# A change to a kernel

A Trainium2 kernel in raw Bass. Each change is traced through the code before it is run; then its result is given, and at the end why.

## The kernel

This version passes the check below. Parts that the changes do not touch are left out, as marked.

~~~python
from contextlib import ExitStack
import concourse.bass as bass
from concourse import mybir
F32 = mybir.dt.float32
F32R = mybir.dt.float32r
BF16 = mybir.dt.bfloat16
I32 = mybir.dt.int32
U8 = mybir.dt.uint8
ALU = mybir.AluOpType
ACT = mybir.ActivationFunctionType
AX = mybir.AxisListType
P = 128
GT = 4
GW = GT * P
TOP_K = 8
CAP = 128
EPS = 1e-5
NEG = -3.0e38
WIN = 8
SOFTPLUS_CAP = 40.0
def wait(eng, sem, value):
    if not isinstance(value, int) or value > 0:
        eng.wait_ge(sem, value)
def run_passes(eng, n, body):
    body(0)
    if n > 2:
        with eng.Fori(1, n - 1) as i:
            body(i)
    if n > 1:
        body(n - 1)
def known(step):
    return isinstance(step, int)
def row_stats(dve, src, stats, mv):
    for j in range(GT):
        dve.bn_stats(stats[:, j, :], src[:, j, :])
    dve.drain()
    for j in range(GT):
        dve.bn_aggr(mv[:, j, 0:2], stats[:, j, :])
    dve.drain()
    return dve.tensor_scalar(mv[:, :, 2], mv[:, :, 1], EPS, None, ALU.add)
def rstd_of(pool, mv, minus_half, rstd):
    return pool.tensor_tensor(rstd[:, :], mv[:, :, 2], minus_half[:, :], ALU.pow)
def normalise(dve, src, xn, mv, rstd):
    for j in range(GT):
        last = dve.tensor_scalar(xn[:, j, :], src[:, j, :], mv[:, j, 0:1], rstd[:, j:j + 1],
                                 ALU.subtract, ALU.mult)
    return last
class Router:
    def __init__(self, sb, tag, E):
        self.logits = sb(tag + "logits", [P, GT, E], F32)
        self.top8 = sb(tag + "top8", [P, GT, TOP_K], F32)
        self.rest = sb(tag + "rest", [P, GT, E], F32)
        self.shifted = sb(tag + "shifted", [P, GT, E], F32)
        self.expd = sb(tag + "expd", [P, GT, E], F32)
        self.mask = sb(tag + "mask", [P, GT, E], F32)
        self.chosen = sb(tag + "chosen", [P, GT, E], BF16)
        self.total = sb(tag + "total", [P, GT], F32)
        self.table = sb(tag + "table", [P, GT, E + 2], F32)
    @staticmethod
    def flat(t):
        return t[:, :, :].rearrange("p j e -> p (j e)")
    def pick(self, dve, E):
# ... lines 63 to 73 left out
    def keep_stats(self, dve, E, mv, rstd):
        dve.tensor_copy(self.table[:, :, E], mv[:, :, 0])
        dve.tensor_copy(self.table[:, :, E + 1], rstd[:, :])
# ... lines 77 to 87 left out
def build_program(nc, x, moe_w, gate_t, w_in, w_out, w_x, w_dt, conv_w, conv_b, b_dt, out):
    B, L, D = x.shape
    T = B * L
    E = gate_t.shape[2]
    KD = D // P
    MC = w_out.shape[1]
    DI = MC * P
    R = w_dt.shape[0]
    IN = (moe_w.shape[2] // (2 * KD + D // P)) if D == 512 else 0
    KI = IN // P
    NG = L // GW
    STEPS = B * NG
    TAPS = conv_w.shape[2]
    PAST = TAPS - 1
    assert B == 2 and E == 64 and 4 * R == P and GT * E <= 512 and D == 512
    assert moe_w.shape[2] == 2 * KD * IN + KI * D
    x_rows = x.rearrange("b l d -> (b l) d")
    out_rows = out.rearrange("b l d -> (b l) d")
    x1 = nc.dram_tensor("x1", [T, D], F32, kind="Internal").ap()
    x2 = nc.dram_tensor("x2", [T, D], F32, kind="Internal").ap()
    tab1 = nc.dram_tensor("tab1", [T, E + 2], F32, kind="Internal").ap()
    tab2 = nc.dram_tensor("tab2", [T, E + 2], F32, kind="Internal").ap()
    def group(rows, b, i):
        g = rows.rearrange("(b g j p) n -> b g p j n", b=B, j=GT, p=P)
        if known(i):
            return g[b, i]
        return g[b, bass.ds(i, 1)].rearrange("g p j n -> p (g j) n")
    with ExitStack() as top:
        def top_sb(name, shape, dt):
            return top.enter_context(nc.sbuf_tensor(name, shape, dt))
        ident = top_sb("ident", [P, P], F32)
        minus_half = top_sb("minus_half", [P, GT], F32)
        win_bits = top_sb("win_bits", [P, P // WIN], BF16)
        gate_sb = top_sb("gate_sb", [P, KD, E], F32)
        windows = top_sb("windows", [P, L // WIN], F32)
        slot_token = top_sb("slot_token", [P, E], I32)
        constants(nc, ident, win_bits, minus_half, gate_sb, gate_t)
        first_routing(nc, top, x_rows, x1, tab1, group, NG, KD, E, D, ident, win_bits, minus_half, gate_sb, windows)
        with WeightRing(nc, moe_w, KD * IN, KI * D, "a") as ring:
            find_slots(nc, T, L, E, ident, windows, slot_token, ring, "a")
            experts(nc, x_rows, tab1, x1, ring, T, E, D, KD, IN, KI, ident, slot_token, "a")
        mixer(nc, x1, x2, out_rows, tab2, group, NG, KD, MC, R, PAST, E, D, L, w_in, w_out, w_x, w_dt,
              conv_w, conv_b, b_dt, ident, win_bits, minus_half, gate_sb, windows)
        with WeightRing(nc, moe_w, KD * IN, KI * D, "b") as ring:
            find_slots(nc, T, L, E, ident, windows, slot_token, ring, "b")
            experts(nc, x2, tab2, out_rows, ring, T, E, D, KD, IN, KI, ident, slot_token, "b")
def constants(nc, ident, win_bits, minus_half, gate_sb, gate_t):
    with ExitStack() as ctx:
        made = ctx.enter_context(nc.semaphore("ident_made"))
        loaded = ctx.enter_context(nc.semaphore("gate_loaded"))
        block = ctx.enter_context(nc.Block())
        @block.gpsimd
        def _(pool):
            pool.memset(ident[:, :], 0.0).then_inc(made, 1)
            pool.memset(win_bits[:, :], 0.0).then_inc(made, 1)
            pool.wait_ge(made, 2)
            pool.affine_select(out=ident[:, :], in_=ident[:, :], compare_op=ALU.not_equal, fill=1.0,
                               base=0, pattern=[[-1, P]], channel_multiplier=1).then_inc(made, 1)
            pool.memset(minus_half[:, :], -0.5).then_inc(made, 1)
            for t in range(WIN):
                pool.wait_ge(made, 4 + t)
                pool.affine_select(out=win_bits[:, :], in_=win_bits[:, :], compare_op=ALU.not_equal,
                                   fill=float(2 ** (WIN - 1 - t)), base=-t,
                                   pattern=[[-WIN, P // WIN]], channel_multiplier=1).then_inc(made, 1)
            pool.wait_ge(made, 4 + WIN)
        @block.sync
        def _(sp):
            sp.dma_start(gate_sb[:, :, :], gate_t).then_inc(loaded, 16)
            sp.wait_ge(loaded, 16)
def first_routing(nc, top, x_rows, x1, tab1, group, NG, KD, E, D, ident, win_bits, minus_half, gate_sb, windows):
    STEPS = 2 * NG
    with ExitStack() as ctx:
        def sb(name, shape, dt):
            return ctx.enter_context(nc.sbuf_tensor("r_" + name, shape, dt))
        def psum(name):
            return ctx.enter_context(nc.psum_tensor("r_" + name, [P, 512], F32))
        def sem(name):
            return ctx.enter_context(nc.semaphore("r_" + name))
        X = [sb(f"x{b}", [P, GT, D], F32) for b in range(2)]
        XN = [sb(f"xn{b}", [P, GT, D], F32) for b in range(2)]
        XT = [sb(f"xt{b}", [P, KD, GW], F32) for b in range(2)]
# ... lines 169 to 192 left out
        block = ctx.enter_context(nc.Block())
        def each(eng, body):
            def one_pass(i):
                for b in range(2):
                    body(i * 2 + b, i, b)
            run_passes(eng, NG, one_pass)
            one_pass(NG)
        def early(s):
            return known(s) and s < 2
        def over(s):
            return known(s) and s >= STEPS
        @block.sync
        def _(sp):
            for b in range(2):
                sp.dma_start(X[b][:, :, :], group(x_rows, b, 0)).then_inc(x_in[b], 16)
            def one_pass(i):
                for b in range(2):
                    sp.wait_ge(x_in[b], i * 16 + 16)
                    sp.dma_start(group(x1, b, i), X[b][:, :, :]).then_inc(x1_out[b], 16)
                if known(i) and i == NG - 1:
                    return
                for b in range(2):
                    sp.wait_ge(xn_made, (i * 2 + b + 1) * GT)
                    sp.wait_ge(x1_out[b], i * 16 + 16)
                    sp.dma_start(X[b][:, :, :], group(x_rows, b, i + 1)).then_inc(x_in[b], 16)
            run_passes(sp, NG, one_pass)
            for b in range(2):
                sp.wait_ge(x1_out[b], 16 * NG)
        @block.vector
        def _(dve):
            def body(s, i, b):
                r = rt[b]
                if not early(s):
                    dve.wait_ge(logits_done, s - 1)
                    dve.tensor_copy(r.flat(r.logits), logit_ps[b][:, 0:GT * E])\
                       .then_inc(logits_read, 1)
                    dve.drain()
                    wait(dve, table_out[b], (i - 1) * 16)
                    r.keep_stats(dve, E, mv[b], rstd[b])
                    r.pick(dve, E).then_inc(chosen_made, 1)
                if not over(s):
                    dve.wait_ge(x_in[b], i * 16 + 16)
                    row_stats(dve, X[b], stats, mv[b])
                    dve.tensor_scalar(neg_mean[b][:, :], mv[b][:, :, 0], -1.0, None, ALU.mult)\
                       .then_inc(var_made, 1)
                    dve.drain()
                if not early(s):
                    dve.wait_ge(exp_made, s - 1)
                    r.weigh(dve, E).then_inc(table_made, 1)
                    dve.wait_ge(chosen_turned, s - 1)
                    h = slice(64 * b, 64 * b + 64)
                    dve.tensor_copy(windows[h, bass.ds((i - 1) * (GW // WIN), GW // WIN)],
                                    chosen_ps[b][h, 0:GW // WIN])
            each(dve, body)
        @block.scalar
        def _(act):
            def body(s, i, b):
                if not early(s):
                    act.wait_ge(chosen_made, s - 1)
                    act.activation(rt[b].flat(rt[b].expd), rt[b].flat(rt[b].shifted), ACT.Exp)\
                       .then_inc(exp_made, 1)
                if over(s):
                    return
                act.wait_ge(shift_made, s + 1)
                for j in range(GT + 1):
                    if j < GT:
                        act.activation(XN[b][:, j, :], X[b][:, j, :], ACT.Identity,
                                       bias=shift[b][:, j:j + 1], scale=rstd[b][:, j:j + 1])\
                           .then_inc(xn_made, 1)
                    if j >= 1:
                        t = j - 1
                        act.wait_ge(turned, s * GT + t + 1)
                        act.activation(XT[b][:, :, t * P:(t + 1) * P],
                                       turn_ps[t % 2][:, :].rearrange("p (k t) -> p k t", k=KD),
                                       ACT.Copy).then_inc(xt_made, 1)
            each(act, body)
        @block.tensor
        def _(pe):
            def body(s, i, b):
                if not early(s):
                    pe.wait_ge(chosen_made, s - 1)
                    turn_mask(pe, chosen_ps[b], rt[b], win_bits, b).then_inc(chosen_turned, 1)
                if over(s):
                    return
                for j in range(GT + 1):
                    if j < GT:
                        pe.wait_ge(xn_made, s * GT + j + 1)
                        wait(pe, xt_made, s * GT + j - 1)
                        for k in range(KD):
                            mm = pe.transpose(turn_ps[j % 2][:, k * P:(k + 1) * P],
                                              XN[b][:, j, k * P:(k + 1) * P], ident[:, :])
                        mm.then_inc(turned, 1)
                    if j == 1 and not early(s):
                        pe.wait_ge(logits_read, s - 1)
                    if j >= 1:
                        pe.wait_ge(xt_made, s * GT + j)
                        mm = tile_logits(pe, logit_ps[b], XT[b], gate_sb, KD, E, j - 1)
                mm.then_inc(logits_done, 1)
            each(pe, body)
        @block.gpsimd
        def _(pool):
            def body(s, i, b):
                if not over(s):
                    pool.wait_ge(var_made, s + 1)
                    rstd_of(pool, mv[b], minus_half, rstd[b]).then_inc(rstd_made, 1)
                    pool.wait_ge(rstd_made, s + 1)
                    pool.tensor_tensor(shift[b][:, :], neg_mean[b][:, :], rstd[b][:, :], ALU.mult)\
                        .then_inc(shift_made, 1)
                if not early(s):
                    pool.wait_ge(table_made, s - 1)
                    pool.dma_start(group(tab1, b, i - 1), rt[b].table[:, :, :])\
                        .then_inc(table_out[b], 16)
            each(pool, body)
            for b in range(2):
                pool.wait_ge(table_out[b], 16 * NG)
def logits(pe, bank, xt, gate_sb, KD, E):
    for j in range(GT):
        mm = tile_logits(pe, bank, xt, gate_sb, KD, E, j)
    return mm
def tile_logits(pe, bank, xt, gate_sb, KD, E, j):
    for k in range(KD):
        mm = pe.matmul(bank[:, j * E:(j + 1) * E], xt[:, k, j * P:(j + 1) * P], gate_sb[:, k, :],
                       start=(k == 0), stop=(k == KD - 1))
    return mm
def turn_mask(pe, bank, router, win_bits, b):
    n = P // WIN
    for j in range(GT):
        mm = pe.matmul(bank[64 * b:64 * b + 64, j * n:(j + 1) * n], router.chosen[:, j, :],
                       win_bits[:, :], start=True, stop=True)
    return mm
RING = 4
class WeightRing(ExitStack):
    def __init__(self, nc, moe_w, GU, DN, tag):
        super().__init__()
        self.moe_w = moe_w
        self.parts = ((0, GU), (GU, GU), (2 * GU, DN))
        self.W = [self.enter_context(nc.sbuf_tensor(f"m{tag}_w{k}", [P, 2 * GU + DN], F32))
                  for k in range(RING)]
        self.landed = [[self.enter_context(nc.semaphore(f"m{tag}_{name}_in{k}")) for k in range(RING)]
                       for name in ("gate", "up", "down")]
    def load(self, sp, e, k, part):
        at, n = self.parts[part]
        rows = self.moe_w[e] if known(e) else \
            self.moe_w[bass.ds(e, 1)].rearrange("a p n -> p (a n)")
        sp.dma_start(self.W[k][:, at:at + n], rows[:, at:at + n]).then_inc(self.landed[part][k], 16)
def find_slots(nc, T, L, E, ident, windows, slot_token, ring, tag):
    LW, NW = L // WIN, T // WIN
    bits = 2 ** WIN
    flag = 2 * bits * NW
    assert LW >= CAP and 2 * flag <= 2 ** 24 and NW & (NW - 1) == 0
    with ExitStack() as ctx:
        def sb(name, shape, dt):
            return ctx.enter_context(nc.sbuf_tensor(f"f{tag}_{name}", shape, dt))
        def sem(name):
            return ctx.enter_context(nc.semaphore(f"f{tag}_{name}"))
# ... lines 348 to 355 left out
        keys = sb("keys", [P, CAP, WIN], F32)
        best = sb("best", [P, CAP], F32)
        both = sb("both", [E, 2 * CAP], F32)
        final = sb("final", [E, CAP], F32)
        raised = sb("raised", [P, E], F32)
        turned_ps = ctx.enter_context(nc.psum_tensor(f"f{tag}_turned", [P, E], F32))
        numbered = sem("numbered")
        final_made = sem("final_made")
        final_turned = sem("final_turned")
        block = ctx.enter_context(nc.Block())
        @block.sync
        def _(sp):
            for k in range(RING):
                for part in range(3):
                    ring.load(sp, k, k, part)
        @block.gpsimd
        def _(pool):
            for b in range(2):
                pool.iota(number[64 * b:64 * b + 64, :], [[-bits, LW]], base=bits * (NW - b * LW),
                          channel_multiplier=0).then_inc(numbered, 1)
            pool.wait_ge(numbered, 2)
            pool.iota(back[:, :], [[-1, WIN]], base=0, channel_multiplier=0).then_inc(numbered, 1)
        @block.vector
        def _(dve):
            def take(keys, best, n):
                for r in range(n // TOP_K):
                    eight = best[:, r * TOP_K:(r + 1) * TOP_K]
                    rest = keys[:, r * TOP_K:]
                    dve.max(eight, rest)
                    dve.drain()
                    dve.match_replace(rest, eight, rest, 0.0)
                    dve.drain()
            dve.tensor_scalar(flags[:, :], windows[:, :], 0.0, float(flag), ALU.is_gt, ALU.mult)
            dve.wait_ge(numbered, 3)
            dve.scalar_tensor_tensor(out=win_keys[:, :], in0=windows[:, :], scalar=1.0,
                                     in1=number[:, :], op0=ALU.mult, op1=ALU.add)
            dve.drain()
            dve.tensor_tensor(win_keys[:, :], win_keys[:, :], flags[:, :], ALU.add)
            dve.drain()
            take(win_keys[:, :], best_win[:, :], CAP)
            dve.tensor_copy(packed[:, :], best_win[:, :])
            dve.drain()
            shift = WIN - (WIN.bit_length() - 1)
            dve.tensor_scalar(first[:, :], packed[:, :], shift, 2 * T - WIN,
                              ALU.logical_shift_right, ALU.bitwise_and)
            for t in range(WIN):
                dve.tensor_scalar(bit[:, :, t], packed[:, :], WIN - 1 - t, 1,
                                  ALU.logical_shift_right, ALU.bitwise_and)
            dve.drain()
            for t in range(WIN):
                dve.scalar_tensor_tensor(out=keys[:, :, t], in0=bit[:, :, t], scalar=float(T),
                                         in1=first[:, :], op0=ALU.mult, op1=ALU.add)
            dve.drain()
            dve.tensor_tensor(keys[:, :, :], keys[:, :, :],
                              back[:, :].rearrange("p (a t) -> p a t", a=1)
                              .broadcast_to([P, CAP, WIN]), ALU.add)
            dve.drain()
            take(keys[:, :, :].rearrange("p c t -> p (c t)"), best[:, :], CAP)
            for b in range(2):
                dve.tensor_copy(both[:, b * CAP:(b + 1) * CAP], best[64 * b:64 * b + 64, :])
            dve.drain()
            take(both[:, :], final[:, :], CAP)
            dve.drain().then_inc(final_made, 1)
            dve.wait_ge(final_turned, 1)
            dve.tensor_scalar(raised[:, :], turned_ps[:, :], float(T), float(T), ALU.is_gt, ALU.mult)
            dve.drain()
            dve.tensor_tensor(raised[:, :], raised[:, :], turned_ps[:, :], ALU.subtract)
            dve.drain()
            dve.tensor_scalar(slot_token[:, :], raised[:, :], float(T), None, ALU.add)
        @block.tensor
        def _(pe):
            pe.wait_ge(final_made, 1)
            pe.transpose(turned_ps[:, :], final[:, :], ident[0:E, 0:E]).then_inc(final_turned, 1)
def experts(nc, src, table, dst, ring, T, E, D, KD, IN, KI, ident, slot_token, tag):
    GU = KD * IN
    with ExitStack() as ctx:
        def sb(name, shape, dt):
            return ctx.enter_context(nc.sbuf_tensor(f"m{tag}_{name}", shape, dt))
        def psum(name, n):
            return ctx.enter_context(nc.psum_tensor(f"m{tag}_{name}", [P, n], F32))
        def sem(name):
            return ctx.enter_context(nc.semaphore(f"m{tag}_{name}"))
        W = ring.W
        XG = [sb(f"xg{k}", [P, D], F32) for k in range(RING)]
# ... lines 440 to 444 left out
        XN = [sb(f"xn{k}", [P, D], F32) for k in range(2)]
        XT = [sb(f"xt{k}", [P, KD, P], F32) for k in range(2)]
# ... lines 447 to 474 left out
        block = ctx.enter_context(nc.Block())
        def each(eng, body):
            def one_pass(i):
                for k in range(RING):
                    body(i, k, i * RING + k)
            run_passes(eng, E // RING, one_pass)
        def beyond(e):
            return known(e) and e >= E
        @block.sync
        def _(sp):
            def body(i, k, e):
                if known(i) and i == 0:
                    return
                for part, done in enumerate((gate_done, up_done, down_done)):
                    sp.wait_ge(done, e - RING + 1)
                    ring.load(sp, e, k, part)
            each(sp, body)
        @block.gpsimd
        def _(pool):
            def hold(e, k, which):
                wait(pool, held, 2 * (e - RING) + which + 1)
                at = slice(2 * k + which, 2 * k + which + 1)
                pool.tensor_tensor(mark[:, at], zero[:, :], zero[:, :], ALU.add).then_inc(held, 1)
            def fetch(e, k):
                wait(pool, xn_made, e - RING + 1)
                pool.tensor_copy(fetched[k][:, :], slot_token[:, bass.ds(e, 1)]).then_inc(indexed, 1)
                pool.wait_ge(indexed, e + 1)
                hold(e, k, 0)
                for rows, there, landed in ((XG[k], src, rows_in[k]), (tab[k], table, tab_in[k])):
                    pool.indirect_dma_start(
                        out=rows[:, :], out_offset=None, in_=there,
                        in_offset=bass.IndirectOffsetOnAxis(ap=fetched[k][:, :], axis=0))\
                        .then_inc(landed, 16)
            pool.memset(zero[:, :], 0.0).then_inc(zeroed, 1)
            pool.wait_ge(zeroed, 1)
            for e in range(RING - 1):
                fetch(e, e)
            def body(i, k, e):
                pool.tensor_copy(stored[k][:, :], slot_token[:, bass.ds(e, 1)]).then_inc(stored_made, 1)
                if not beyond(e + RING - 1):
                    fetch(e + RING - 1, (k + RING - 1) % RING)
                pool.wait_ge(stored_made, e + 1)
                wait(pool, added, e * 16)
                pool.wait_ge(result_made, e + 1)
                hold(e, k, 1)
                pool.indirect_dma_start(
                    out=dst, out_offset=bass.IndirectOffsetOnAxis(ap=stored[k][:, :], axis=0),
                    in_=result[k % 2][:, :], in_offset=None, compute_op=ALU.add).then_inc(added, 16)
            each(pool, body)
            pool.wait_ge(added, 16 * E)
        @block.vector
        def _(dve):
            def norm(i, e, k):
                dve.wait_ge(rows_in[k], i * 16 + 16)
                wait(dve, x_turned, e - 1)
                dve.wait_ge(tab_in[k], i * 16 + 16)
                dve.tensor_scalar(XN[k % 2][:, :], XG[k][:, :], tab[k][:, E:E + 1],
                                  tab[k][:, E + 1:E + 2], ALU.subtract, ALU.mult).then_inc(xn_made, 1)
            def mul(e, k):
                dve.wait_ge(act_made, e + 1)
                dve.wait_ge(up_done, e + 1)
                dve.tensor_tensor(gu[k % 2][:, :], act_g[k % 2][:, :], up_ps[:, :], ALU.mult)\
                   .then_inc(gu_made, 1)
            norm(0, 0, 0)
            norm(0, 1, 1)
            mul(0, 0)
            def body(i, k, e):
                if not beyond(e + 2):
                    norm(i + (k + 2) // RING, e + 2, (k + 2) % RING)
                if not beyond(e + 1):
                    mul(e + 1, k + 1)
                dve.wait_ge(down_done, e + 1)
                wait(dve, added, (e - 1) * 16)
                dve.tensor_scalar(result[k % 2][:, :], down_ps[k % 2][:, :],
                                  tab[k][:, bass.ds(e, 1)], None, ALU.mult).then_inc(result_made, 1)
            each(dve, body)
        @block.scalar
        def _(act):
            def copy_xt(e, k):
                act.wait_ge(x_turned, e + 1)
                act.activation(XT[k % 2][:, :, :].rearrange("p k c -> p (k c)"), x_ps[:, :], ACT.Copy)\
                   .then_inc(xt_made, 1)
            def silu(e, k):
                act.wait_ge(gate_done, e + 1)
                act.activation(act_g[k % 2][:, :], gate_ps[:, :], ACT.Silu).then_inc(act_made, 1)
            copy_xt(0, 0)
            silu(0, 0)
            copy_xt(1, 1)
            def body(i, k, e):
                if not beyond(e + 1):
                    silu(e + 1, k + 1)
                act.wait_ge(gu_turned, e + 1)
                act.activation(guT[k % 2][:, :, :].rearrange("p k c -> p (k c)"), gu_ps[:, :], ACT.Copy)\
                   .then_inc(guT_made, 1)
                if not beyond(e + 2):
                    copy_xt(e + 2, k)
            each(act, body)
        @block.tensor
        def _(pe):
            def turn_x(e, k):
                pe.wait_ge(xn_made, e + 1)
                for c in range(KD):
                    mm = pe.transpose(x_ps[:, c * P:(c + 1) * P], XN[k % 2][:, c * P:(c + 1) * P],
                                      ident[:, :])
                mm.then_inc(x_turned, 1)
            def project(bank, k, part):
                w = W[k % RING]
                for c in range(KD):
                    at = part * GU + c * IN
                    mm = pe.matmul(bank[:, :], XT[k % 2][:, c, :], w[:, at:at + IN],
                                   start=(c == 0), stop=(c == KD - 1))
                return mm
            def gate(i, e, k):
                pe.wait_ge(gate_in[k % RING], i * 16 + 16)
                pe.wait_ge(xt_made, e + 1)
                wait(pe, act_made, e)
                project(gate_ps, k, 0).then_inc(gate_done, 1)
            def up(i, e, k):
                pe.wait_ge(up_in[k % RING], i * 16 + 16)
                project(up_ps, k, 1).then_inc(up_done, 1)
            turn_x(0, 0)
            gate(0, 0, 0)
            up(0, 0, 0)
            turn_x(1, 1)
            def body(i, k, e):
                if not beyond(e + 1):
                    gate(i + (k + 1) // RING, e + 1, k + 1)
                pe.wait_ge(gu_made, e + 1)
                for c in range(KI):
                    mm = pe.transpose(gu_ps[:, c * P:(c + 1) * P], gu[k % 2][:, c * P:(c + 1) * P],
                                      ident[:, :])
                mm.then_inc(gu_turned, 1)
                if not beyond(e + 1):
                    up(i + (k + 1) // RING, e + 1, k + 1)
                if not beyond(e + 2):
                    turn_x(e + 2, k)
                pe.wait_ge(guT_made, e + 1)
                pe.wait_ge(down_in[k], i * 16 + 16)
                wait(pe, result_made, e - 1)
                for c in range(KI):
                    at = 2 * GU + c * D
                    mm = pe.matmul(down_ps[k % 2][:, :], guT[k % 2][:, c, :], W[k][:, at:at + D],
                                   start=(c == 0), stop=(c == KI - 1))
                mm.then_inc(down_done, 1)
            each(pe, body)
def mixer(nc, x1, x2, out_rows, tab2, group, NG, KD, MC, R, PAST, E, D, L, w_in, w_out, w_x, w_dt,
          conv_w, conv_b, b_dt, ident, win_bits, minus_half, gate_sb, windows):
    STEPS = 2 * NG
    DI = MC * P
    XT_TURNS = (1, 3, 4, 5)
    assert len(XT_TURNS) == KD
    with ExitStack() as ctx:
        def sb(name, shape, dt):
            return ctx.enter_context(nc.sbuf_tensor("c_" + name, shape, dt))
        def psum(name):
            return ctx.enter_context(nc.psum_tensor("c_" + name, [P, GW], F32))
        def sem(name):
            return ctx.enter_context(nc.semaphore("c_" + name))
        w_in_hi = sb("w_in_hi", [P, KD, 2 * DI], F32R)
        w_in_lo = sb("w_in_lo", [P, KD, 2 * DI], F32R)
        w_out_hi = sb("w_out_hi", [P, MC, D], F32R)
        w_out_lo = sb("w_out_lo", [P, MC, D], F32R)
        w_x_hi = sb("w_x_hi", [P, MC, P], F32R)
        w_x_lo = sb("w_x_lo", [P, MC, P], F32R)
        w_dt_parts = sb("w_dt_parts", [P, DI], F32R)
        taps = sb("taps", [P, MC, PAST + 1], F32)
        conv_bias = sb("conv_bias", [P, MC], F32)
        dt_bias = sb("dt_bias", [P, MC], F32)
        X = [sb(f"x{b}", [P, GT, D], F32) for b in range(2)]
        XN = sb("xn", [P, GT, D], F32)
        xt_hi = sb("xt_hi", [P, KD, GW], F32R)
        xt_lo = sb("xt_lo", [P, KD, GW], F32R)
        x2t = sb("x2t", [P, KD, GW], F32)
        gated = sb("gated", [P, MC, GW], F32)
# ... lines 649 to 654 left out
        dt_parts = sb("dt_parts", [P, GW], F32R)
        past = [sb(f"past{b}", [P, MC, PAST], F32) for b in range(2)]
        stats = sb("stats", [P, GT, 6], F32)
        mv, mv2 = (sb(f"mv{n}", [P, GT, 3], F32) for n in (1, 2))
        rstd, rstd2 = (sb(f"rstd{n}", [P, GT], F32) for n in (1, 2))
        router = Router(sb, "rt_", E)
        x_in = [sem(f"x_in{b}") for b in range(2)]
        with ExitStack() as prep:
            flat = "p k n -> p (k n)"
            half = MC // 2
            assert 2 * DI == GT * D and half * D == GT * D and half * GW == GT * D
            stage = [XN[:, :, :].rearrange(flat), x2t[:, :, :].rearrange(flat)]
            stage += [gated[:, h * half:(h + 1) * half, :].rearrange(flat) for h in range(2)]
            S = len(stage)
            landed = [prep.enter_context(nc.semaphore(f"p_landed{k}")) for k in range(S)]
            small_in = prep.enter_context(nc.semaphore("p_small_in"))
            hi_made = prep.enter_context(nc.semaphore("p_hi_made"))
            lo_made = prep.enter_context(nc.semaphore("p_lo_made"))
            block = prep.enter_context(nc.Block())
            pieces = [(slice(0, 2 * DI), w_in[:, k, :], stage[k % S],
                       w_in_hi[:, k, :], w_in_lo[:, k, :]) for k in range(KD)]
            pieces += [(slice(0, half * D), w_out[:, h * half:(h + 1) * half, :].rearrange(flat),
                        stage[(KD + h) % S],
                        w_out_hi[:, h * half:(h + 1) * half, :].rearrange(flat),
                        w_out_lo[:, h * half:(h + 1) * half, :].rearrange(flat)) for h in range(2)]
            four = "p m (c r) -> p m c r"
            pieces += [(slice(0, MC * R), w_x.rearrange("p m r -> p (m r)"),
                        stage[len(pieces) % S][:, 0:MC * R]
                        .rearrange("p (m a r) -> p m a r", m=MC, a=1).broadcast_to([P, MC, 4, R]),
                        w_x_hi[:, :, :].rearrange(four, c=4), w_x_lo[:, :, :].rearrange(four, c=4))]
            N = len(pieces)
            dt_stage, dt_turn = stage[N % S], N // S
            @block.sync
            def _(sp):
                for n, (cols, src, _, _, _) in enumerate(pieces):
                    wait(sp, lo_made, n - S + 1)
                    sp.dma_start(stage[n % S][:, cols], src).then_inc(landed[n % S], 16)
                sp.wait_ge(lo_made, N - S + 1)
                for c in range(4):
                    sp.dma_start(dt_stage[c * R:(c + 1) * R, 0:DI], w_dt)\
                      .then_inc(landed[N % S], 16)
                for dst, src in ((taps, conv_w), (conv_bias, conv_b), (dt_bias, b_dt)):
                    sp.dma_start(dst[:], src).then_inc(small_in, 16)
                for b in range(2):
                    sp.dma_start(X[b][:, :, :], group(x1, b, 0)).then_inc(x_in[b], 16)
                sp.wait_ge(small_in, 48)
            @block.scalar
            def _(act):
                for n, (_, _, whole, hi, _) in enumerate(pieces):
                    act.wait_ge(landed[n % S], 16 * (n // S + 1))
                    act.activation(hi, whole, ACT.Copy).then_inc(hi_made, 1)
                act.wait_ge(landed[N % S], 16 * (dt_turn + 4))
                act.activation(w_dt_parts[:, :], dt_stage[:, 0:DI], ACT.Copy).then_inc(hi_made, 1)
            @block.vector
            def _(dve):
                for b in range(2):
                    dve.memset(past[b][:, :, :], 0.0)
                for n, (_, _, whole, hi, lo) in enumerate(pieces):
                    dve.wait_ge(hi_made, n + 1)
                    dve.tensor_tensor(lo, whole, hi, ALU.subtract).then_inc(lo_made, 1)
                dve.wait_ge(hi_made, N + 1)
                low = slice(2 * R, 4 * R)
                dve.tensor_tensor(w_dt_parts[low, :], dt_stage[low, 0:DI], w_dt_parts[low, :],
                                  ALU.subtract)
        chunk_ps = [psum(f"chunk{k}") for k in range(2)]
        dt_ps = psum("dt")
        v_ps = [dt_ps] + chunk_ps
        turn_ps = psum("turn")
        out_ps = [psum(f"out{j}") for j in range(GT)]
        var_made = sem("var_made")
        rstd_made = sem("rstd_made")
        xn_made = sem("xn_made")
        res_made = sem("res_made")
# ... lines 728 to 766 left out
        block = ctx.enter_context(nc.Block())
        def each(eng, body):
            def one_pass(i):
                for b in range(2):
                    body(i * 2 + b, i, b)
            run_passes(eng, NG, one_pass)
            body(STEPS, NG, 0)
        def first(s):
            return known(s) and s == 0
        def early(s):
            return known(s) and s < 2
        def over(s):
            return known(s) and s >= STEPS
        def before(i, b):
            return (i, 0) if b == 1 else (i - 1, 1)
        @block.sync
        def _(sp):
            def body(s, i, b):
                if not first(s):
                    pi, pb = before(i, b)
                    if not over(s + 1):
                        sp.wait_ge(xn2_made, s)
                        sp.wait_ge(x2_out[pb], pi * 32 + 32)
                        sp.dma_start(X[pb][:, :, :], group(x1, pb, pi + 1)).then_inc(x_in[pb], 16)
            each(sp, body)
            for b in range(2):
                sp.wait_ge(x2_out[b], 32 * NG)
            sp.wait_ge(table_out, 16 * STEPS)
        def norm1(dve, s, i, b):
            dve.wait_ge(x_in[b], i * 16 + 16)
            row_stats(dve, X[b], stats, mv).then_inc(var_made, 1)
            dve.drain()
            dve.wait_ge(rstd_made, s + 1)
            normalise(dve, X[b], XN, mv, rstd).then_inc(xn_made, 1)
        def low_xt(dve, s, k):
            dve.wait_ge(xt_hi_made, s * KD + k + 1)
            dve.tensor_tensor(xt_lo[:, k, :], turn_ps[:, :], xt_hi[:, k, :], ALU.subtract)\
               .then_inc(xt_made, 1)
        @block.vector
        def _(dve):
# ... lines 807 to 809 left out
            def take_past(c, m, b):
                wait(dve, conv_made, c - 1)
                dve.tensor_copy(xs[m % 2][:, 0:PAST], past[b][:, m, :]).then_inc(past_in, 1)
            def convolve(c, m, b):
                t = temp[m % 2][:, :]
# ... lines 815 to 825 left out
            def cap(v, m):
                dve.wait_ge(v_done, v + 1)
                if m >= 4:
                    dve.wait_ge(y_made, v - 3)
                dve.tensor_scalar(chain[m % 4][:, :], v_ps[m % 3][:, :], dt_bias[:, m:m + 1],
                                  SOFTPLUS_CAP, ALU.add, ALU.min).then_inc(v_capped, 1)
            def softplus(v, m):
# ... lines 833 to 837 left out
                dve.wait_ge(gate_made, v + 1)
                dve.tensor_tensor(gated[:, m, :], gated[:, m, :], t, ALU.mult).then_inc(y_made, 1)
            def read_logits(s):
                dve.wait_ge(logits_done, s)
                dve.tensor_copy(router.flat(router.logits), turn_ps[:, 0:GT * E])\
                   .then_inc(logits_read, 1)
            def keep_mask(s, i, b):
                dve.wait_ge(chosen_turned, s + 1)
                h = slice(64 * b, 64 * b + 64)
                dve.tensor_copy(windows[h, bass.ds(i * (GW // WIN), GW // WIN)],
                                turn_ps[h, 0:GW // WIN]).then_inc(chosen_read, 1)
            for m in range(2):
                take_past(m, m, 0)
            def body(s, i, b):
                pi, pb = before(i, b)
                if not first(s):
                    dve.wait_ge(out_done, s * MC)
                    for j in range(GT):
                        last = dve.tensor_tensor(X[pb][:, j, :], X[pb][:, j, :], out_ps[j][:, :], ALU.add)
                    last.then_inc(x2_made, 1)
                    dve.drain()
                    row_stats(dve, X[pb], stats, mv2).then_inc(var2_made, 1)
# ... lines 860 to 918 left out
            def high_xt(s, k):
                act.wait_ge(turned, s * KD + k + 1)
                act.activation(xt_hi[:, k, :], turn_ps[:, :], ACT.Copy).then_inc(xt_hi_made, 1)
            def copy_x2t(s, k):
                act.wait_ge(turned2, (s - 1) * KD + k + 1)
                act.activation(x2t[:, k, :], turn_ps[:, :], ACT.Copy).then_inc(x2t_made, 1)
# ... lines 925 to 933 left out
            def high_y(v, m):
                act.wait_ge(y_made, v + 1)
                if m >= 2:
                    act.wait_ge(out_done, v - 1)
                act.activation(half_hi[m % 2][:, :], gated[:, m, :], ACT.Copy).then_inc(y_hi_made, 1)
# ... lines 939 to 974 left out
                def exps():
                    act.wait_ge(chosen_made, s)
                    act.activation(router.flat(router.expd), router.flat(router.shifted), ACT.Exp)\
                       .then_inc(exps_made, 1)
# ... lines 979 to 999 left out
        def _(pool):
            pool.wait_ge(var_made, 1)
            rstd_of(pool, mv, minus_half, rstd).then_inc(rstd_made, 1)
            pool.wait_ge(xn_made, 1)
            pool.tensor_tensor(X[0][:, :, :], X[0][:, :, :], XN[:, :, :], ALU.add).then_inc(res_made, 1)
            def store_table(s, pi, pb):
                pool.wait_ge(table_made, s)
                pool.dma_start(group(tab2, pb, pi), router.table[:, :, :]).then_inc(table_out, 16)
            def body(s, i, b):
                pi, pb = before(i, b)
                def low_xc(m):
                    pool.wait_ge(xc_hi_made, s * MC + m + 1)
                    pool.tensor_tensor(half_lo[m % 2][:, :], gated[:, m, :], half_hi[m % 2][:, :],
                                       ALU.subtract).then_inc(xc_made, 1)
                def store_x2(rows):
                    pool.dma_start(group(rows, pb, pi), X[pb][:, :, :]).then_inc(x2_out[pb], 16)
                if not first(s):
                    pool.wait_ge(var2_made, s)
                    rstd_of(pool, mv2, minus_half, rstd2).then_inc(rstd2_made, 1)
                if over(s):
                    store_x2(x2)
                    store_x2(out_rows)
                    store_table(s, pi, pb)
                    return
                for m in range(MC):
                    low_xc(m)
                    if not first(s) and m in (2, 3):
                        store_x2((x2, out_rows)[m - 2])
                for m in range(MC):
                    c = s * MC + m
                    pool.wait_ge(z_read, c + 1)
                    pool.wait_ge(xc_made, c + 1)
                    pool.tensor_tensor(gated[:, m, :], gated[:, m, :], silu_z[m % 2][:, :], ALU.mult)\
                        .then_inc(gate_made, 1)
                    if m == 4 and not over(s + 1):
                        pool.wait_ge(var_made, s + 2)
                        rstd_of(pool, mv, minus_half, rstd).then_inc(rstd_made, 1)
                for m in range(MC):
                    v = s * MC + m
                    pool.wait_ge(y_hi_made, v + 1)
                    pool.tensor_tensor(half_lo[m % 2][:, :], gated[:, m, :], half_hi[m % 2][:, :],
                                       ALU.subtract).then_inc(y_parts_made, 1)
                    if not over(s + 1) and m < GT:
                        if m == 0:
                            pool.wait_ge(xn_made, s + 2)
                        n = 1 - b
                        part = pool.tensor_tensor(X[n][:, m, :], X[n][:, m, :], XN[:, m, :], ALU.add)
                        if m == GT - 1:
                            part.then_inc(res_made, 1)
                if not first(s):
                    store_table(s, pi, pb)
            each(pool, body)
        @block.tensor
        def _(pe):
            def three(bank, a, b, start, stop):
                pe.matmul(bank, a[0], b[0], start=start, stop=False)
                pe.matmul(bank, a[0], b[1], start=False, stop=False)
                return pe.matmul(bank, a[1], b[0], start=False, stop=stop)
            def turn(src, k):
                for j in range(GT):
                    mm = pe.transpose(turn_ps[:, j * P:(j + 1) * P], src[:, j, k * P:(k + 1) * P],
                                      ident[:, :])
                return mm
# ... lines 1063 to 1164 left out
def kernel(**inputs):
# ... lines 1166 to 1170 left out
    def rows_on_partitions(w):
        return np.ascontiguousarray(w.reshape(-1, P, w.shape[1]).transpose(1, 0, 2))
    E, inner, D = a["ffn_w_gate"].shape
    R = a["attn_W_dt"].shape[1]
# ... lines 1175 to 1190 left out
    aps = {name: nc.dram_tensor(name, v.shape, m.dt.from_np(v.dtype), kind="ExternalInput").ap()
           for name, v in arrays.items()}
    shape = arrays["x"].shape
    out = nc.dram_tensor("out", shape, m.dt.float32, kind="ExternalOutput").ap()
# ... lines 1195 to 1198 left out
~~~

## The check

Each version is built for the chip and then run in the instruction-level simulator with its race detector on. The run must end, and the outputs must be finite and agree with the reference within bounds. A version can fail by a data race, a semaphore race, a deadlock, NaN or inf, wrong values, a read of memory that it has not written, or a refusal by the build. The simulator fills memory that was never written with NaN and refuses most reads of bytes that still belong to an earlier tile. The race detector takes semaphore waits and drains, with what follows from them, as order. Queue order serves between TensorE's matmuls and transposes, except in the row-tile case below; on another engine it does not order a compute instruction's write after an earlier compute instruction's read, whatever the distance. It also counts as data races, when nothing orders them, two engines on one PSUM bank and 32-partition quadrant, reads included; two matmuls from different row tiles of one tiling mode into one bank and quadrant; and two Pool instructions in which different Q7 cores both read or both write the same 16 partitions, the cores being counted from each operand's start partition. A wait on an engine's compute instruction covers its earlier compute instructions. Most reads of SBUF or PSUM bytes last written under another tensor's name are refused, padding included.

## Change 1, to the kernel above

~~~diff
--- before.py
+++ after.py
@@ -123,13 +123,14 @@
         slot_token = top_sb("slot_token", [P, E], I32)
         constants(nc, ident, win_bits, minus_half, gate_sb, gate_t)
         first_routing(nc, top, x_rows, x1, tab1, group, NG, KD, E, D, ident, win_bits, minus_half, gate_sb, windows)
-        with WeightRing(nc, moe_w, KD * IN, KI * D, "a") as ring:
-            find_slots(nc, T, L, E, ident, windows, slot_token, ring, "a")
-            experts(nc, x_rows, tab1, x1, ring, T, E, D, KD, IN, KI, ident, slot_token, "a")
-        mixer(nc, x1, x2, out_rows, tab2, group, NG, KD, MC, R, PAST, E, D, L, w_in, w_out, w_x, w_dt,
-              conv_w, conv_b, b_dt, ident, win_bits, minus_half, gate_sb, windows)
+        with MixerWeights(nc, w_in, w_x, w_dt, KD, MC, R) as mixer_w:
+            with WeightRing(nc, moe_w, KD * IN, KI * D, "a") as ring:
+                find_slots(nc, T, L, E, ident, windows, slot_token, ring, mixer_w, "a")
+                experts(nc, x_rows, tab1, x1, ring, T, E, D, KD, IN, KI, ident, slot_token, "a")
+            mixer(nc, x1, x2, out_rows, tab2, group, NG, KD, MC, R, PAST, E, D, L, mixer_w, w_out,
+                  conv_w, conv_b, b_dt, ident, win_bits, minus_half, gate_sb, windows)
         with WeightRing(nc, moe_w, KD * IN, KI * D, "b") as ring:
-            find_slots(nc, T, L, E, ident, windows, slot_token, ring, "b")
+            find_slots(nc, T, L, E, ident, windows, slot_token, ring, None, "b")
             experts(nc, x2, tab2, out_rows, ring, T, E, D, KD, IN, KI, ident, slot_token, "b")
 def constants(nc, ident, win_bits, minus_half, gate_sb, gate_t):
     with ExitStack() as ctx:
@@ -335,7 +336,60 @@
         rows = self.moe_w[e] if known(e) else \
             self.moe_w[bass.ds(e, 1)].rearrange("a p n -> p (a n)")
         sp.dma_start(self.W[k][:, at:at + n], rows[:, at:at + n]).then_inc(self.landed[part][k], 16)
-def find_slots(nc, T, L, E, ident, windows, slot_token, ring, tag):
+class MixerWeights(ExitStack):
+    def __init__(self, nc, w_in, w_x, w_dt, KD, MC, R):
+        super().__init__()
+        DI = MC * P
+        def sb(name, shape):
+            return self.enter_context(nc.sbuf_tensor("w_" + name, shape, F32R))
+        self.nc, self.w_dt, self.R, self.DI = nc, w_dt, R, DI
+        self.in_hi, self.in_lo = sb("in_hi", [P, KD, 2 * DI]), sb("in_lo", [P, KD, 2 * DI])
+        self.x_hi, self.x_lo = sb("x_hi", [P, MC, P]), sb("x_lo", [P, MC, P])
+        self.dt_parts = sb("dt_parts", [P, DI])
+        four = "p m (c r) -> p m c r"
+        self.pieces = [(2 * DI, w_in[:, k, :], lambda stage: stage,
+                        self.in_hi[:, k, :], self.in_lo[:, k, :]) for k in range(KD)]
+        self.pieces += [(MC * R, w_x.rearrange("p m r -> p (m r)"),
+                         lambda stage: stage[:, 0:MC * R].rearrange("p (m a r) -> p m a r", m=MC, a=1)
+                         .broadcast_to([P, MC, 4, R]),
+                         self.x_hi[:, :, :].rearrange(four, c=4),
+                         self.x_lo[:, :, :].rearrange(four, c=4))]
+    def begin(self, ctx):
+        nc = self.nc
+        self.stage = [ctx.enter_context(nc.sbuf_tensor(f"w_stage{k}", [P, 2 * self.DI], F32))[:, :]
+                      for k in range(2)]
+        self.landed = [ctx.enter_context(nc.semaphore(f"w_landed{k}")) for k in range(2)]
+        self.hi_made = ctx.enter_context(nc.semaphore("w_hi_made"))
+        self.lo_made = ctx.enter_context(nc.semaphore("w_lo_made"))
+        self.last = len(self.pieces)
+        self.dt_landed = 16 * (self.last // 2 + 4)
+    def load(self, sp):
+        for n, (cols, src, _, _, _) in enumerate(self.pieces):
+            wait(sp, self.lo_made, n - 1)
+            sp.dma_start(self.stage[n % 2][:, 0:cols], src).then_inc(self.landed[n % 2], 16)
+        n = self.last
+        sp.wait_ge(self.lo_made, n - 1)
+        for c in range(4):
+            sp.dma_start(self.stage[n % 2][c * self.R:(c + 1) * self.R, 0:self.DI], self.w_dt)\
+              .then_inc(self.landed[n % 2], 16)
+    def make_hi(self, act):
+        for n, (_, _, view, hi, _) in enumerate(self.pieces):
+            act.wait_ge(self.landed[n % 2], 16 * (n // 2 + 1))
+            act.activation(hi, view(self.stage[n % 2]), ACT.Copy).then_inc(self.hi_made, 1)
+        n = self.last
+        act.wait_ge(self.landed[n % 2], self.dt_landed)
+        act.activation(self.dt_parts[:, :], self.stage[n % 2][:, 0:self.DI], ACT.Copy)\
+           .then_inc(self.hi_made, 1)
+    def make_lo(self, pool):
+        for n, (_, _, view, hi, lo) in enumerate(self.pieces):
+            pool.wait_ge(self.hi_made, n + 1)
+            pool.tensor_tensor(lo, view(self.stage[n % 2]), hi, ALU.subtract).then_inc(self.lo_made, 1)
+        pool.wait_ge(self.hi_made, self.last + 1)
+        pool.wait_ge(self.lo_made, self.last)
+        rows = slice(2 * self.R, 4 * self.R)
+        pool.tensor_tensor(self.dt_parts[rows, :], self.stage[self.last % 2][rows, 0:self.DI],
+                           self.dt_parts[rows, :], ALU.subtract).then_inc(self.lo_made, 1)
+def find_slots(nc, T, L, E, ident, windows, slot_token, ring, mixer_w, tag):
     LW, NW = L // WIN, T // WIN
     bits = 2 ** WIN
     flag = 2 * bits * NW
@@ -362,9 +416,17 @@
         numbered = sem("numbered")
         final_made = sem("final_made")
         final_turned = sem("final_turned")
+        if mixer_w:
+            mixer_w.begin(ctx)
         block = ctx.enter_context(nc.Block())
+        if mixer_w:
+            @block.scalar
+            def _(act):
+                mixer_w.make_hi(act)
         @block.sync
         def _(sp):
+            if mixer_w:
+                mixer_w.load(sp)
             for k in range(RING):
                 for part in range(3):
                     ring.load(sp, k, k, part)
@@ -375,6 +437,8 @@
                           channel_multiplier=0).then_inc(numbered, 1)
             pool.wait_ge(numbered, 2)
             pool.iota(back[:, :], [[-1, WIN]], base=0, channel_multiplier=0).then_inc(numbered, 1)
+            if mixer_w:
+                mixer_w.make_lo(pool)
         @block.vector
         def _(dve):
             def take(keys, best, n):
@@ -617,7 +681,7 @@
                                    start=(c == 0), stop=(c == KI - 1))
                 mm.then_inc(down_done, 1)
             each(pe, body)
-def mixer(nc, x1, x2, out_rows, tab2, group, NG, KD, MC, R, PAST, E, D, L, w_in, w_out, w_x, w_dt,
+def mixer(nc, x1, x2, out_rows, tab2, group, NG, KD, MC, R, PAST, E, D, L, mixer_w, w_out,
           conv_w, conv_b, b_dt, ident, win_bits, minus_half, gate_sb, windows):
     STEPS = 2 * NG
     DI = MC * P
@@ -630,13 +694,11 @@
             return ctx.enter_context(nc.psum_tensor("c_" + name, [P, GW], F32))
         def sem(name):
             return ctx.enter_context(nc.semaphore("c_" + name))
-        w_in_hi = sb("w_in_hi", [P, KD, 2 * DI], F32R)
-        w_in_lo = sb("w_in_lo", [P, KD, 2 * DI], F32R)
+        w_in_hi, w_in_lo = mixer_w.in_hi, mixer_w.in_lo
+        w_x_hi, w_x_lo = mixer_w.x_hi, mixer_w.x_lo
+        w_dt_parts = mixer_w.dt_parts
         w_out_hi = sb("w_out_hi", [P, MC, D], F32R)
         w_out_lo = sb("w_out_lo", [P, MC, D], F32R)
-        w_x_hi = sb("w_x_hi", [P, MC, P], F32R)
-        w_x_lo = sb("w_x_lo", [P, MC, P], F32R)
-        w_dt_parts = sb("w_dt_parts", [P, DI], F32R)
         taps = sb("taps", [P, MC, PAST + 1], F32)
         conv_bias = sb("conv_bias", [P, MC], F32)
         dt_bias = sb("dt_bias", [P, MC], F32)
@@ -662,37 +724,16 @@
         with ExitStack() as prep:
             flat = "p k n -> p (k n)"
             half = MC // 2
-            assert 2 * DI == GT * D and half * D == GT * D and half * GW == GT * D
-            stage = [XN[:, :, :].rearrange(flat), x2t[:, :, :].rearrange(flat)]
-            stage += [gated[:, h * half:(h + 1) * half, :].rearrange(flat) for h in range(2)]
-            S = len(stage)
-            landed = [prep.enter_context(nc.semaphore(f"p_landed{k}")) for k in range(S)]
+            parts = [slice(h * half, (h + 1) * half) for h in range(2)]
+            assert D == GW
+            landed = [prep.enter_context(nc.semaphore(f"p_landed{h}")) for h in range(2)]
             small_in = prep.enter_context(nc.semaphore("p_small_in"))
             hi_made = prep.enter_context(nc.semaphore("p_hi_made"))
-            lo_made = prep.enter_context(nc.semaphore("p_lo_made"))
             block = prep.enter_context(nc.Block())
-            pieces = [(slice(0, 2 * DI), w_in[:, k, :], stage[k % S],
-                       w_in_hi[:, k, :], w_in_lo[:, k, :]) for k in range(KD)]
-            pieces += [(slice(0, half * D), w_out[:, h * half:(h + 1) * half, :].rearrange(flat),
-                        stage[(KD + h) % S],
-                        w_out_hi[:, h * half:(h + 1) * half, :].rearrange(flat),
-                        w_out_lo[:, h * half:(h + 1) * half, :].rearrange(flat)) for h in range(2)]
-            four = "p m (c r) -> p m c r"
-            pieces += [(slice(0, MC * R), w_x.rearrange("p m r -> p (m r)"),
-                        stage[len(pieces) % S][:, 0:MC * R]
-                        .rearrange("p (m a r) -> p m a r", m=MC, a=1).broadcast_to([P, MC, 4, R]),
-                        w_x_hi[:, :, :].rearrange(four, c=4), w_x_lo[:, :, :].rearrange(four, c=4))]
-            N = len(pieces)
-            dt_stage, dt_turn = stage[N % S], N // S
             @block.sync
             def _(sp):
-                for n, (cols, src, _, _, _) in enumerate(pieces):
-                    wait(sp, lo_made, n - S + 1)
-                    sp.dma_start(stage[n % S][:, cols], src).then_inc(landed[n % S], 16)
-                sp.wait_ge(lo_made, N - S + 1)
-                for c in range(4):
-                    sp.dma_start(dt_stage[c * R:(c + 1) * R, 0:DI], w_dt)\
-                      .then_inc(landed[N % S], 16)
+                for h, at in enumerate(parts):
+                    sp.dma_start(gated[:, at, :], w_out[:, at, :]).then_inc(landed[h], 16)
                 for dst, src in ((taps, conv_w), (conv_bias, conv_b), (dt_bias, b_dt)):
                     sp.dma_start(dst[:], src).then_inc(small_in, 16)
                 for b in range(2):
@@ -700,22 +741,19 @@
                 sp.wait_ge(small_in, 48)
             @block.scalar
             def _(act):
-                for n, (_, _, whole, hi, _) in enumerate(pieces):
-                    act.wait_ge(landed[n % S], 16 * (n // S + 1))
-                    act.activation(hi, whole, ACT.Copy).then_inc(hi_made, 1)
-                act.wait_ge(landed[N % S], 16 * (dt_turn + 4))
-                act.activation(w_dt_parts[:, :], dt_stage[:, 0:DI], ACT.Copy).then_inc(hi_made, 1)
+                for h, at in enumerate(parts):
+                    act.wait_ge(landed[h], 16)
+                    act.activation(w_out_hi[:, at, :].rearrange(flat), gated[:, at, :].rearrange(flat),
+                                   ACT.Copy).then_inc(hi_made, 1)
             @block.vector
             def _(dve):
                 for b in range(2):
                     dve.memset(past[b][:, :, :], 0.0)
-                for n, (_, _, whole, hi, lo) in enumerate(pieces):
-                    dve.wait_ge(hi_made, n + 1)
-                    dve.tensor_tensor(lo, whole, hi, ALU.subtract).then_inc(lo_made, 1)
-                dve.wait_ge(hi_made, N + 1)
-                low = slice(2 * R, 4 * R)
-                dve.tensor_tensor(w_dt_parts[low, :], dt_stage[low, 0:DI], w_dt_parts[low, :],
-                                  ALU.subtract)
+                for h, at in enumerate(parts):
+                    dve.wait_ge(hi_made, h + 1)
+                    dve.tensor_tensor(w_out_lo[:, at, :].rearrange(flat),
+                                      gated[:, at, :].rearrange(flat),
+                                      w_out_hi[:, at, :].rearrange(flat), ALU.subtract)
         chunk_ps = [psum(f"chunk{k}") for k in range(2)]
         dt_ps = psum("dt")
         v_ps = [dt_ps] + chunk_ps
~~~

### Trace

1. Hunks in order.
- `build_program`: `MixerWeights` opens around ring "a", `find_slots`, `experts` and `mixer`.
- New class: F32R tensors `in_hi`, `in_lo`, `x_hi`, `x_lo`, `dt_parts`; two F32 stages; semaphores `w_landed0/1`, `w_hi_made`, `w_lo_made`; `load`, `make_hi`, `make_lo`.
- `find_slots`: `begin(ctx)`, a scalar block, `load` before the ring loads.
- Pool block: `make_lo` after the iotas.
- `mixer` signature; five weight tensors become aliases.
- Prep: the four-stage rotation and `lo_made` go; `w_out` lands in halves of `gated`.
- Prep scalar and vector split only `w_out`.

2. Sizes. D = 512 gives KD = 4; `4 * R == P` gives R = 32. The passing assert `2 * DI == GT * D` gives DI = 1024, MC = 8, half = 4. There are KD + 1 = 5 pieces, so `last` = 5 and `dt_landed` = 16 * (2 + 4) = 96.

3. Landed counts. Stage 0 takes n = 0, 2, 4; ACT waits `16 * (n // 2 + 1)` = 16, 32, 48. Stage 1 takes n = 1, 3 (16, 32), then four `w_dt` DMAs: 32 + 64 = 96, equal to `dt_landed`. Can a partial count meet a wait? DMA n = 2 issues after `lo_made` ≥ 1, which follows `hi_made` ≥ 1, which follows the wait for 16. So one piece is in flight per semaphore. The four `w_dt` DMAs share one semaphore and only their full total is awaited.

4. Stage reuse. `wait(sp, self.lo_made, n - 1)`: n = 0 and 1 give −1 and 0 and are skipped; n = 2 waits 1 (Pool has read piece 0), n = 4 waits 3 (piece 2). The `w_dt` loads wait 4, the Pool read of piece 3 in stage 1. ACT's reads are covered because Pool waited `hi_made` ≥ n + 1. The chain DMA, ACT, Pool, next DMA always advances, so no cycle forms. The ring loads only start later.

5. Do Pool instructions clash across Q7 cores? The Trainium skill, "GPSIMD Engine Reference", states that consecutive Pool instructions are no barrier between cores. The five lo subtractions start at partition 0 on every operand, so core k keeps partitions 16k to 16k+15. The last one uses `rows` = 64:128; counted from 64, core 0 works on 64 to 79, which core 4 handled before. `pool.wait_ge(self.lo_made, self.last)` waits for 5, all earlier subtractions, and covers the iotas too. The first subtraction follows the `back` iota with no wait, on different tensors and both starting at partition 0. The `number` iota at partition 64 is ordered by `pool.wait_ge(numbered, 2)`.

6. Operands. All new Pool operands are SBUF, none PSUM. DMAs go to F32 stages, so no DMA casts into F32R on the SP queue. Both inputs of the `dt_parts` subtraction start at partition 64. Whether Pool may write an F32R output, the Trainium skill does not say; `low_xc` writes `half_lo` from Pool, but its declaration is left out. This stays open and unproven.

7. Writers. `in_hi`, `x_hi` and all of `dt_parts` are written by ACT under the `w_` names; the lo tensors by Pool. The mixer aliases are the same handles. Piece 4 reads `stage[:, 0:256]`, just loaded. The `dt` copy reads columns 0:1024 on 128 partitions, filled by four blocks of 32. In prep, `gated[:, at, :]` is [128, 4, 512], like `w_out[:, at, :]`; ACT waits `landed[h]` 16 and DVE waits `hi_made` h + 1. Each half is loaded once, so the removed `lo_made` has nothing left to guard.

8. Space is the large change. The weights used to be allocated inside `mixer`, after ring "a" had closed; they now sit beneath it. Bytes per partition:
- `in_hi`, `in_lo`: 4 × 2048 × 4 = 32768 each, 65536.
- `x_hi`, `x_lo`: 8 × 128 × 4 = 4096 each, 8192.
- `dt_parts`: 4096.
Sum 77824 (76 KiB). Stages add 2 × 2048 × 4 = 16384 during `find_slots`.

9. Ring size. Each `W` holds 2·KD·IN + KI·D = 8·IN + 4·IN = 12·IN floats, 48·IN bytes; RING = 4 gives 192·IN. IN is not printed. `project` writes `bank[:, :]` with N = IN, so IN ≤ 512, and KI = IN/128. The Trainium skill, "SBUF — State Buffer", gives 224 KiB active and about 208 KiB (212992) after the descriptor scratch.
- IN = 512: ring 98304. With weights 176128, with stages 192512.
- IN = 256: ring 49152; with weights and stages 143360.
- IN = 128: ring 24576.

10. The rest of `find_slots`. `keys` 128 × 8 × 4 = 4096, `best` 512, `both` 1024, `final` 512, `raised` 256: 6400. Top level: `ident` 512, `minus_half` 16, `win_bits` 32, `gate_sb` 1024, `slot_token` 256: 1840, plus `windows` at L/2 bytes. The declarations of `number`, `flags`, `win_keys`, `bit`, `first`, `packed`, `best_win`, `back` are left out. The asserts give LW ≥ 128 and 1024·NW ≤ 2^24, so L lies between 1024 and 65536. At IN = 512 the printed part is 200752 before `windows`, leaving about 12,100 bytes for `windows` and eight unseen tensors. At IN = 256 about 61 KB remain. The total cannot be completed.

11. `experts` "a". Printed tensors: `XG` 4 × 2048 = 8192, `XN` 4096, `XT` 4096: 16384. At IN = 512: 176128 + 1840 + 16384 = 194352, leaving about 18,500 for `windows` and for the tensors whose declarations are left out, `tab`, `result`, `gu`, `act_g`, `guT` among them. From their uses, `result` has two [P, 512] buffers and `gu`, `act_g`, `guT` two of IN columns each; at four bytes that is 16384, and four `tab` of 66 columns add 1056. That leaves at most about 1,000 bytes before `windows`, so IN = 512 would very probably overflow. At IN = 256 the printed part is 145200 and everything fits. `mixer` holds the same tensors as before.

12. Block ends. The final Pool subtraction raises `lo_made` to 6, which nobody awaits; `mixer` reads `dt_parts` two blocks later, after Pool semaphore chains in `experts` that the other engines wait on. A wait on a later Pool compute instruction covers it. Stage bytes reused by `experts` tensors are written only in a later block; what a block exit enforces is not printed.

13. Weighing. Counts, stage reuse and first writers all close on printed lines. The riskiest new access is the `dt_parts[rows, :]` subtraction on Pool at partition 64, closed by `pool.wait_ge(self.lo_made, self.last)`. The open threat is a build refusal: 76 KiB now coexist with the ring, fatal if IN = 512 and harmless at 256 or less, with the Pool F32R output a smaller doubt. Such a refusal would come first, but the printed lines do not establish it. The forecast is a pass, with a refusal by the build as the likeliest alternative.

Verdict before the run: it passes the check (chance of passing: 62 in 100).

### Result

The version passed the check.

## Why change 1 passed

A near version failed with a data race:

~~~text
RaceCondition: Serialization hazard (Pool instruction with Q7 core 4 reading SBUF partitions 64-79 then Pool instruction with Q7 core 0 reading SBUF partitions 64-79): the earlier instruction is Pool instruction #74 and engine Pool is only synchronized with Pool instructions through #73 when the current instruction issues; two Q7 cores both reading, or both writing, the same 16 SBUF partitions at the same time can corrupt data and hang the Pool engine (seen on trn2 hardware). Make the Pool engine wait for the earlier instruction's completion before it issues the current one.
Earlier instruction:
[cut]
~~~

From that version to this one:

~~~diff
--- before.py
+++ after.py
@@ -386,4 +386,5 @@
             pool.tensor_tensor(lo, view(self.stage[n % 2]), hi, ALU.subtract).then_inc(self.lo_made, 1)
         pool.wait_ge(self.hi_made, self.last + 1)
+        pool.wait_ge(self.lo_made, self.last)
         rows = slice(2 * self.R, 4 * self.R)
         pool.tensor_tensor(self.dt_parts[rows, :], self.stage[self.last % 2][rows, 0:self.DI],
~~~

The weakest place is the last instruction of `make_lo`. The five subtractions in the loop start at partition 0 on every operand, so Q7 core 4 handles partitions 64-79. The final one uses `rows = slice(2 * self.R, 4 * self.R)`, which is 64:128 with R = 32. Cores are counted from the operand's start partition, so core 0 now handles 64-79. That is the pair the near version's message names: core 4 then core 0, both reading partitions 64-79.

The rule comes from the check and the message: two Pool instructions in which different cores both read or both write the same 16 partitions need a completion wait or an explicit drain between them. The Trainium skill, "GPSIMD Engine Reference", agrees that consecutive Pool instructions are no barrier between cores.

Without the added line, the only guard is `hi_made` reaching 6. That follows the `w_dt` loads, issued after `lo_made` reached 4, so subtractions 0 to 3 are ordered and subtraction 4 is not. This fits "synchronized ... through #73", with #74 likely the `x_lo` subtraction. `pool.wait_ge(self.lo_made, self.last)` waits for 5 and covers it. In the kernel before the change this subtraction ran on VectorE, outside the rule. Behaviour on a chip: not run.

The trace in hindsight. Step 5 decided it, naming `pool.wait_ge(self.lo_made, self.last)` as the guard between core 4 and core 0 on partitions 64-79.

Step 10's bound on L stands on a recount: `2 * flag <= 2 ** 24` gives NW ≤ 16384, so T ≤ 131072 and L ≤ 65536. Step 12 miscounts in "two blocks later": the `experts` block and the prep block of `mixer` lie between and neither reads `dt_parts`, so the read comes three blocks later; its conclusion is unchanged.

Steps 9 to 11 rested on the unprinted IN and on left-out declarations; step 12 rested on unprinted block-exit behaviour. The pass settles that the build finds space for the 77824 bytes beside the ring and accepts F32R outputs from Pool. The value of IN remains unknown.

To carry over. When an operation on a partition range that does not start at 0 moves onto Pool, check whether it and an earlier Pool instruction have different Q7 cores both read or both write the same 16 partitions; if so, a wait that covers the earlier instruction, or an explicit drain, must stand before it. A chain through other engines may cover all but the last earlier instruction, so count how far it reaches.
